# Graph layer: GELU high/low split moved partly to the Pool engine, a four-slot hidden buffer, V evacuation shared by two engines, softmax of graph 1 advanced

A Trainium2 kernel in raw Bass, reviewed for correctness before it was run.

## The reference

~~~python
import numpy as np
import jax
import jax.numpy as jnp
def _softmax(x, axis=-1):
    return jax.nn.softmax(x, axis=axis)
def _gelu(x):
    return jax.nn.gelu(x, approximate=True)
def _silu(x):
    return jax.nn.silu(x)
def _sigmoid(x):
    return jax.nn.sigmoid(x)
def _layernorm(x, axis=-1, eps=1e-05):
    m = jnp.mean(x, axis=axis, keepdims=True)
    v = jnp.var(x, axis=axis, keepdims=True)
    return (x - m) / jnp.sqrt(v + eps)
def _scatter_add(tgt, idx, src, axis=0):
    return tgt.at[idx].add(src)
def _segment_sum(src, seg, n):
    return jax.ops.segment_sum(src, seg, n)
kernel_name = 'mk_adj_seq_d1_adj_r2_b36a2c'
def setup_inputs(seed: int=0):
    np.random.seed(seed)
    _w = jnp.asarray
    def _rec_inputs():
        import jax
        import jax.numpy as jnp
        _gk = jax.random.key(seed)
        x = -0.0005207 + 1.001 * jax.random.normal(jax.random.fold_in(_gk, 1), (64, 128, 256), jnp.float32)
        _a = jax.random.bernoulli(jax.random.fold_in(_gk, 2), 0.0625, (64, 128, 128))
        adj = _a
        return (x, adj)
    x, adj = _rec_inputs()
    def _L0_gnn_setup():
        import jax, jax.numpy as jnp
        import numpy as np
        HIDDEN = 256
        HEADS = 8
        HEAD_DIM = HIDDEN // HEADS
        D_FF = 4 * HIDDEN
        NEG = -1000000000.0
        def _layernorm(x, g, b, eps=1e-05):
            mu = jnp.mean(x, axis=-1, keepdims=True)
            var = jnp.var(x, axis=-1, keepdims=True)
            return (x - mu) * jax.lax.rsqrt(var + eps) * g + b
        key = jax.random.key(seed)
        ks = jax.random.split(key, 16)
        B, S = (2, 1024)
        s = 1.0 / np.sqrt(HIDDEN)
        inp = {'x': jax.random.normal(ks[0], (B, S, HIDDEN), dtype=jnp.float32), 'adj_mask': jax.random.bernoulli(ks[1], 0.5, (B, S, S)), 'ln1_g': jnp.ones((HIDDEN,), jnp.float32), 'ln1_b': jnp.zeros((HIDDEN,), jnp.float32), 'ln2_g': jnp.ones((HIDDEN,), jnp.float32), 'ln2_b': jnp.zeros((HIDDEN,), jnp.float32), 'Wq': jax.random.uniform(ks[2], (HIDDEN, HIDDEN), jnp.float32, -s, s), 'bq': jnp.zeros((HIDDEN,), jnp.float32), 'Wk': jax.random.uniform(ks[3], (HIDDEN, HIDDEN), jnp.float32, -s, s), 'bk': jnp.zeros((HIDDEN,), jnp.float32), 'Wv': jax.random.uniform(ks[4], (HIDDEN, HIDDEN), jnp.float32, -s, s), 'bv': jnp.zeros((HIDDEN,), jnp.float32), 'Wo': jax.random.uniform(ks[5], (HIDDEN, HIDDEN), jnp.float32, -s, s), 'bo': jnp.zeros((HIDDEN,), jnp.float32), 'W1': jax.random.uniform(ks[6], (HIDDEN, D_FF), jnp.float32, -s, s), 'b1': jnp.zeros((D_FF,), jnp.float32), 'W2': jax.random.uniform(ks[7], (D_FF, HIDDEN), jnp.float32, -1.0 / np.sqrt(D_FF), 1.0 / np.sqrt(D_FF)), 'b2': jnp.zeros((HIDDEN,), jnp.float32)}
        return inp
    _L0_gnn_all = _L0_gnn_setup()
    _L0_gnn_in = {k: v for k, v in _L0_gnn_all.items() if k in ('ln1_g', 'ln1_b', 'ln2_g', 'ln2_b', 'Wq', 'bq', 'Wk', 'bk', 'Wv', 'bv', 'Wo', 'bo', 'W1', 'b1', 'W2', 'b2')}
    del _L0_gnn_all
    return {'x': x, 'adj': adj, 'L0_gnn_ln1_g': _L0_gnn_in['ln1_g'], 'L0_gnn_ln1_b': _L0_gnn_in['ln1_b'], 'L0_gnn_ln2_g': _L0_gnn_in['ln2_g'], 'L0_gnn_ln2_b': _L0_gnn_in['ln2_b'], 'L0_gnn_Wq': _L0_gnn_in['Wq'], 'L0_gnn_bq': _L0_gnn_in['bq'], 'L0_gnn_Wk': _L0_gnn_in['Wk'], 'L0_gnn_bk': _L0_gnn_in['bk'], 'L0_gnn_Wv': _L0_gnn_in['Wv'], 'L0_gnn_bv': _L0_gnn_in['bv'], 'L0_gnn_Wo': _L0_gnn_in['Wo'], 'L0_gnn_bo': _L0_gnn_in['bo'], 'L0_gnn_W1': _L0_gnn_in['W1'], 'L0_gnn_b1': _L0_gnn_in['b1'], 'L0_gnn_W2': _L0_gnn_in['W2'], 'L0_gnn_b2': _L0_gnn_in['b2']}
def reference(x, adj, L0_gnn_ln1_g, L0_gnn_ln1_b, L0_gnn_ln2_g, L0_gnn_ln2_b, L0_gnn_Wq, L0_gnn_bq, L0_gnn_Wk, L0_gnn_bk, L0_gnn_Wv, L0_gnn_bv, L0_gnn_Wo, L0_gnn_bo, L0_gnn_W1, L0_gnn_b1, L0_gnn_W2, L0_gnn_b2):
    import jax
    import jax.numpy as jnp
    def _L0_gnn_ref(x, adj_mask, ln1_g, ln1_b, ln2_g, ln2_b, Wq, bq, Wk, bk, Wv, bv, Wo, bo, W1, b1, W2, b2):
        import jax, jax.numpy as jnp
        import numpy as np
        HIDDEN = 256
        HEADS = 8
        HEAD_DIM = HIDDEN // HEADS
        D_FF = 4 * HIDDEN
        NEG = -1000000000.0
        def _layernorm(x, g, b, eps=1e-05):
            mu = jnp.mean(x, axis=-1, keepdims=True)
            var = jnp.var(x, axis=-1, keepdims=True)
            return (x - mu) * jax.lax.rsqrt(var + eps) * g + b
        B, S, H = x.shape
        nx = _layernorm(x, ln1_g, ln1_b)
        q = (nx @ Wq + bq).reshape(B, S, HEADS, HEAD_DIM)
        k = (nx @ Wk + bk).reshape(B, S, HEADS, HEAD_DIM)
        v = (nx @ Wv + bv).reshape(B, S, HEADS, HEAD_DIM)
        scores = jnp.einsum('bqhd,bkhd->bhqk', q, k) / np.sqrt(HEAD_DIM)
        scores = jnp.where(adj_mask[:, None, :, :], scores, NEG)
        attn = jax.nn.softmax(scores, axis=-1)
        out = jnp.einsum('bhqk,bkhd->bqhd', attn, v).reshape(B, S, H)
        out = out @ Wo + bo
        x = x + out
        nx = _layernorm(x, ln2_g, ln2_b)
        mlp = jax.nn.gelu(nx @ W1 + b1, approximate=False) @ W2 + b2
        return x + mlp
    x = _L0_gnn_ref(x, adj, L0_gnn_ln1_g, L0_gnn_ln1_b, L0_gnn_ln2_g, L0_gnn_ln2_b, L0_gnn_Wq, L0_gnn_bq, L0_gnn_Wk, L0_gnn_bk, L0_gnn_Wv, L0_gnn_bv, L0_gnn_Wo, L0_gnn_bo, L0_gnn_W1, L0_gnn_b1, L0_gnn_W2, L0_gnn_b2)
    return x
_drawn_inputs = setup_inputs
def setup_inputs(seed=0):
    import zlib
    import numpy as np
    out = dict(_drawn_inputs(seed))
    spreads = {'L0_gnn_ln1_g': (1.0, 0.547),
     'L0_gnn_ln1_b': (0.0, 0.1),
     'L0_gnn_ln2_g': (1.0, 0.2),
     'L0_gnn_ln2_b': (0.0, 0.382),
     'L0_gnn_bq': (0.0, 0.8),
     'L0_gnn_bk': (0.0, 0.8),
     'L0_gnn_bv': (0.0, 0.1),
     'L0_gnn_bo': (0.0, 0.1),
     'L0_gnn_b1': (0.0, 0.1),
     'L0_gnn_b2': (0.0, 0.1)}
    factors = {}
    for name, (base, spread) in spreads.items():
        noise = np.random.default_rng([zlib.crc32(name.encode()), seed]).standard_normal(out[name].shape)
        drawn = base * np.exp(spread * noise) if base else spread * noise
        out[name] = jnp.asarray(drawn.astype(out[name].dtype))
    for name, factor in factors.items():
        out[name] = (out[name] * factor).astype(out[name].dtype)
    return out
~~~

## The kernel before

This version passed the check below.

~~~python
from contextlib import ExitStack
import concourse.bass as bass
from concourse import mybir
F32 = mybir.dt.float32
F32R = mybir.dt.float32r
I32 = mybir.dt.int32
U8 = mybir.dt.uint8
ALU = mybir.AluOpType
ACT = mybir.ActivationFunctionType
P = 128
G = 4
HEADS = 8
EPS = 1e-5
MASKED = 1e30
RSQRT_GUESS = 1597463007.0
NEWTON = 3
RS_PARTS = 1 + NEWTON
RS_STEPS = 5 + 3 * NEWTON
BANK_COLS = 512
TA, TB, WA, WB = 4, 5, 6, 7
XT = 2
UP_BANKS = (WA, WB, TA, TB, 0, 1, 2, 3)
def wait(eng, sem, value):
    if isinstance(value, int) and value <= 0:
        return
    eng.wait_ge(sem, value)
def hold_for(eng, sem, value, passed):
    if isinstance(value, int):
        return wait(eng, sem, value)
    eng.wait_ge(sem, value)
    eng.sem_inc(passed, 1)
def graph_layer(nc, x, adj, ln1_g, ln1_b, ln2_g, ln2_b, Wq, bq, Wk, bk, Wv, bv, Wo, bo, W1, b1, W2, b2, out):
    B, S, H = x.shape
    FF = W1.shape[1]
    NG = B // G
    D = H // HEADS
    KC = H // P
    FC = FF // P
    R = P // D
    TOK = G * P
    SCALE = float(D) ** -0.5
    assert S == P and D == 32 and TOK == BANK_COLS and KC == 2
    with ExitStack() as ctx:
        def sb(name, shape, dt=F32):
            return ctx.enter_context(nc.sbuf_tensor(name, shape, dt))
        def sem(name):
            return ctx.enter_context(nc.semaphore(name))
        ps = ctx.enter_context(nc.psum_tensor("ps", [P, 8, BANK_COLS], F32))
        w_hi = sb("w_hi", [P, 4, KC, H], F32R)
        w_lo = sb("w_lo", [P, 4, KC, H], F32R)
        w1_hi = sb("w1_hi", [P, KC, FF], F32R)
        w1_lo = sb("w1_lo", [P, KC, FF], F32R)
        w2_hi = sb("w2_hi", [P, FC, H], F32R)
        w2_lo = sb("w2_lo", [P, FC, H], F32R)
        stage_a = sb("stage_a", [P, 4, KC, H])
        stage_b = sb("stage_b", [P, KC, FF])
        stage_c = sb("stage_c", [P, FC, H])
        g1c, b1c, g2c, b2c = (sb(n, [P, KC]) for n in ("g1c", "b1c", "g2c", "b2c"))
        bqkv = sb("bqkv", [P, 3, KC])
        bff = sb("bff", [P, FC])
        qkv_bias = sb("qkv_bias", [P, 3, KC])
        ff_bias = sb("ff_bias", [P, FC])
        v_bias_wide = sb("v_bias_wide", [P, KC, P])
        bo_row = sb("bo_row", [P, H])
        b2_row = sb("b2_row", [P, H])
        o_bias_row = sb("o_bias_row", [P, H])
        ident = sb("ident", [P, P])
        x_in = sb("x_in", [P, G, H])
        adj_in = sb("adj_in", [P, G, S], U8)
        mask = sb("mask", [P, G, S])
        x_res = sb("x_res", [P, G, H])
        x_hat = sb("x_hat", [P, G, H])
        xT_hi = sb("xT_hi", [P, KC, TOK], F32R)
        xT_lo = sb("xT_lo", [P, KC, TOK], F32R)
        qT = sb("qT", [P, KC, TOK])
        kT = sb("kT", [P, KC, TOK])
        v_sb = sb("v_sb", [P, G, H])
        masked = sb("masked", [P, 2, HEADS, S])
        row_max = sb("row_max", [P, 2, HEADS])
        neg_max = sb("neg_max", [P, 2, HEADS])
        prob = sb("prob", [P, 2, HEADS, S])
        row_sum = sb("row_sum", [P, 2, HEADS])
        inv_sum = sb("inv_sum", [P, 2, HEADS])
        prob_n = sb("prob_n", [P, 2, HEADS, S])
        pT = sb("pT", [P, HEADS, S])
        oT_hi = sb("oT_hi", [P, KC, P], F32R)
        oT_lo = sb("oT_lo", [P, KC, P], F32R)
        x2 = sb("x2", [P, G, H])
        x2_res = sb("x2_res", [P, G, H])
        x2_hat = sb("x2_hat", [P, G, H])
        x2T_hi = sb("x2T_hi", [P, KC, TOK], F32R)
        x2T_lo = sb("x2T_lo", [P, KC, TOK], F32R)
        h_f32 = sb("h_f32", [P, 2, TOK])
        h_hi = sb("h_hi", [P, FC, TOK], F32R)
        h_lo = sb("h_lo", [P, FC, TOK], F32R)
        y_out = sb("y_out", [P, G, H])
        st = [sb(f"st{n}", [P, G, 6]) for n in (1, 2)]
        mv = [sb(f"mv{n}", [P, G, 2]) for n in (1, 2)]
        neg_mu = [sb(f"neg_mu{n}", [P, G]) for n in (1, 2)]
        rstd = [sb(f"rstd{n}", [P, G]) for n in (1, 2)]
        rs_tmp = [[sb(f"rs_{t}{n}", [P, G]) for t in ("var_eps", "neg_half", "a")] for n in (1, 2)]
        half_bits = sb("half_bits", [P, G], I32)
        wa_in, wb_in, wc_in, vec_in = (sem(n) for n in ("wa_in", "wb_in", "wc_in", "vec_in"))
        x_loaded, adj_loaded, y_stored = (sem(n) for n in ("x_loaded", "adj_loaded", "y_stored"))
        ident_ready, bias_mm, bias_ready, wide_ready, orow_mm, orow_ready, w_ready, fold = (
            sem(n) for n in ("ident_ready", "bias_mm", "bias_ready", "wide_ready", "orow_mm", "orow_ready",
                             "w_ready", "fold"))
        ff_bias_ready = sem("ff_bias_ready")
        pe_xT, pe_qk, pe_v, pe_score, pe_pT, pe_pv, pe_wo, pe_x2T, pe_w1, pe_w2 = (
            sem(n) for n in ("pe_xT", "pe_qk", "pe_v", "pe_score", "pe_pT", "pe_pv", "pe_wo", "pe_x2T",
                             "pe_w1", "pe_w2"))
        xT_hi_ok, qk_ok, exp_ok, x2T_hi_ok, h_f32_ok, h_hi_ok, pT_a_ok, oT_hi_ok = (
            sem(n) for n in ("xT_hi_ok", "qk_ok", "exp_ok", "x2T_hi_ok", "h_f32_ok", "h_hi_ok", "pT_a_ok",
                             "oT_hi_ok"))
        xT_lo_ok, v_ok, max_ok, neg_max_ok, inv_ok, x2T_lo_ok, h_lo_ok, pT_b_ok, oT_lo_ok, x2_ok, y_ok = (
            sem(n) for n in ("xT_lo_ok", "v_ok", "max_ok", "neg_max_ok", "inv_ok", "x2T_lo_ok", "h_lo_ok",
                             "pT_b_ok", "oT_lo_ok", "x2_ok", "y_ok"))
        x2_hat_b_ok = sem("x2_hat_b_ok")
        stats_ok = [sem(f"stats{n}_ok") for n in (1, 2)]
        mv_ok = [sem(f"mv{n}_ok") for n in (1, 2)]
        rs_step = [sem(f"rs_step{n}") for n in (1, 2)]
        prob_n_ok, x_hat_ok, x_res_ok, x2_res_ok, x2_hat_a_ok, mask_ok = (
            sem(n) for n in ("prob_n_ok", "x_hat_ok", "x_res_ok", "x2_res_ok", "x2_hat_a_ok", "mask_ok"))
        pool_passed, dve_passed = sem("pool_passed"), sem("dve_passed")
        block = ctx.enter_context(nc.Block())
        @block.sync
        def _(sp):
            def load_group(i, first_graph):
                wait(sp, x_hat_ok, i * G)
                wait(sp, x_res_ok, i * G)
                wait(sp, mask_ok, i)
                sp.dma_start(x_in[:, :, :], x[bass.ds(first_graph, G)].rearrange("g p d -> p g d")).then_inc(x_loaded, 16)
                sp.dma_start(adj_in[:, :, :], adj[bass.ds(first_graph, G)].rearrange("g p d -> p g d")).then_inc(adj_loaded, 16)
            def store_group(m, first_graph):
                for j in range(G):
                    wait(sp, y_ok, 1 + m * G + (j + 1))
                    sp.dma_start(out[bass.ds(first_graph + j, 1)].rearrange("g p d -> p (g d)"),
                                 y_out[:, j, :]).then_inc(y_stored, 16)
            sp.sem_inc(y_stored, 1)
            sp.sem_inc(y_ok, 1)
            load_group(0, 0)
            for n, w in enumerate((Wq, Wk, Wv, Wo)):
                sp.dma_start(stage_a[:, n, :, :], w.rearrange("(c p) n -> p c n", p=P)).then_inc(wa_in, 16)
            sp.dma_start(stage_b[:, :, :], W1.rearrange("(c p) n -> p c n", p=P)).then_inc(wb_in, 16)
            sp.dma_start(stage_c[:, :, :], W2.rearrange("(c p) n -> p c n", p=P)).then_inc(wc_in, 16)
            load_group(1, G)
            with sp.Fori(1, NG - 1) as i:
                ahead = sp.snap(i * G + G)
                behind = [sp.snap(i * G - G + j) for j in range(G)]
                load_group(i + 1, ahead)
                for j in range(G):
                    sp.wait_ge(y_ok, 1 + i * G - G + (j + 1))
                    sp.dma_start(out[bass.ds(behind[j], 1)].rearrange("g p d -> p (g d)"),
                                 y_out[:, j, :]).then_inc(y_stored, 16)
            store_group(NG - 2, (NG - 2) * G)
            store_group(NG - 1, (NG - 1) * G)
            sp.wait_ge(y_stored, 1 + 16 * B)
        @block.tensor
        def _(pe):
            def split_mm(dst, pairs, before_lo=lambda: None):
                passes = [p for sh, sl, mh, ml in pairs for p in ((sh, mh), (sl, mh))]
                passes += [(sh, ml) for sh, sl, mh, ml in pairs]
                for n, (s, m) in enumerate(passes):
                    if n == 2 * len(pairs):
                        before_lo()
                    last = pe.matmul(dst, s, m, start=(n == 0), stop=(n == len(passes) - 1))
                return last
            def transpose_group(src, bank, done):
                for c in range(KC):
                    for j in range(G):
                        last = pe.transpose(ps[:, bank + c, j * P:(j + 1) * P], src[:, j, c * P:(c + 1) * P], ident[:, :])
                    last.then_inc(done, 1)
            def transpose_x(i):
                wait(pe, x_hat_ok, i * G + G)
                transpose_group(x_hat, XT, pe_xT)
            def q_k(i, products):
                for b in products:
                    n, c = divmod(b, KC)
                    cols = slice(c * P, (c + 1) * P)
                    if b == 0:
                        wait(pe, xT_hi_ok, i * KC + KC)
                        wait(pe, max_ok, i * G * KC)
                    split_mm(ps[:, b, :],
                             [(w_hi[:, n, k, cols], w_lo[:, n, k, cols], xT_hi[:, k, :], xT_lo[:, k, :])
                              for k in range(KC)], lambda: wait(pe, xT_lo_ok, i * KC + KC)).then_inc(pe_qk, 1)
            def values(i, graphs):
                for j in graphs:
                    if j == 0:
                        wait(pe, x2_ok, i * G)
                    if j == 1:
                        wait(pe, y_ok, 1 + i * G - G)
                    rows = slice(j * P, (j + 1) * P)
                    split_mm(ps[:, (WA, WB, TA, TB)[j], 0:H],
                             [(xT_hi[:, k, rows], xT_lo[:, k, rows], w_hi[:, 2, k, :], w_lo[:, 2, k, :])
                              for k in range(KC)]).then_inc(pe_v, 1)
            def scores(i, j):
                if j == 0:
                    wait(pe, qk_ok, i * 4 + 4)
                else:
                    wait(pe, max_ok, i * G * KC + j * KC)
                    if j == 2:
                        wait(pe, h_hi_ok, i * FC)
                rows = slice(j * P, (j + 1) * P)
                for c in range(KC):
                    for r in range(R):
                        part = slice(r * D, (r + 1) * D)
                        last = pe.matmul(ps[:, r, c * P:(c + 1) * P], qT[part, c, rows], kT[part, c, rows],
                                         start=True, stop=True)
                last.then_inc(pe_score, 1)
            def transpose_probs(i, j):
                if j == 0:
                    wait(pe, v_ok, i * G + G)
                    wait(pe, h_hi_ok, i * FC - 4)
                else:
                    wait(pe, oT_hi_ok, i * G + j)
                    wait(pe, oT_lo_ok, i * G + j)
                for c in range(KC):
                    wait(pe, prob_n_ok, i * G * KC + (j * KC + c + 1))
                    for r in range(R):
                        last = pe.transpose(ps[:, TA + c, r * P:(r + 1) * P], prob_n[:, j % 2, c * R + r, :], ident[:, :])
                    last.then_inc(pe_pT, 1)
            def attend(i, j):
                wait(pe, pT_a_ok, i * G + (j + 1))
                wait(pe, pT_b_ok, i * G + (j + 1))
                for c in range(KC):
                    for r in range(R):
                        h = c * R + r
                        last = pe.matmul(ps[r * D:(r + 1) * D, TA, c * P:(c + 1) * P], v_sb[:, j, h * D:(h + 1) * D],
                                         pT[:, h, :], start=True, stop=True)
                last.then_inc(pe_pv, 1)
            def project(i, j):
                wait(pe, oT_hi_ok, i * G + (j + 1))
                wait(pe, oT_lo_ok, i * G + (j + 1))
                wait(pe, x2_ok, i * G + j)
                split_mm(ps[:, WA, 0:H], [(oT_hi[:, k, :], oT_lo[:, k, :], w_hi[:, 3, k, :], w_lo[:, 3, k, :])
                                          for k in range(KC)]).then_inc(pe_wo, 1)
            def mlp_transpose(m, v_read):
                wait(pe, v_ok, v_read)
                wait(pe, x2_hat_a_ok, m * 2 + 2)
                wait(pe, x2_hat_b_ok, m * 2 + 2)
                transpose_group(x2_hat, TA, pe_x2T)
            def mlp_up(m, scores_read):
                wait(pe, x2T_hi_ok, m * KC + KC)
                for f in range(FC):
                    cols = slice(f * P, (f + 1) * P)
                    if f == 4:
                        wait(pe, max_ok, scores_read)
                    split_mm(ps[:, UP_BANKS[f], :],
                             [(w1_hi[:, k, cols], w1_lo[:, k, cols], x2T_hi[:, k, :], x2T_lo[:, k, :])
                              for k in range(KC)], lambda: wait(pe, x2T_lo_ok, m * KC + KC)).then_inc(pe_w1, 1)
            def mlp_down(m, j, half=None):
                rows = slice(j * P, (j + 1) * P)
                passes = [p for f in range(FC) for p in ((h_hi[:, f, rows], w2_hi[:, f, :]),
                                                         (h_hi[:, f, rows], w2_lo[:, f, :]),
                                                         (h_lo[:, f, rows], w2_hi[:, f, :]))]
                first, end = {None: (0, 3 * FC), 0: (0, 3 * FC // 2), 1: (3 * FC // 2, 3 * FC)}[half]
                if first == 0:
                    wait(pe, y_ok, 1 + m * G + j)
                    if j == 0:
                        wait(pe, h_hi_ok, m * FC + 2)
                for n in range(first, end):
                    if j == 0 and n % 3 == 0 and n > 3:
                        wait(pe, h_hi_ok, m * FC + (n // 3 + 1))
                    if j == 0 and n % 3 == 2:
                        wait(pe, h_lo_ok, m * FC + (n // 3 + 1))
                    last = pe.matmul(ps[:, WB, 0:H], *passes[n], start=(n == 0), stop=(n == 3 * FC - 1))
                if end == 3 * FC:
                    last.then_inc(pe_w2, 1)
            def body(i, with_mlp, with_next):
                m = i - 1
                q_k(i, (0,))
                if with_mlp:
                    project(m, G - 1)
                q_k(i, (1, 2, 3))
                values(i, (0, 1))
                scores(i, 0)
                values(i, (2, 3))
                if with_mlp:
                    mlp_transpose(m, i * G + G)
                scores(i, 1)
                if with_mlp:
                    mlp_up(m, i * G * KC + 2 * KC)
                for j in range(G):
                    last = j == G - 1
                    if with_mlp and last:
                        mlp_down(m, j, 0)
                    transpose_probs(i, j)
                    if j >= 1:
                        project(i, j - 1)
                    if with_next and last:
                        transpose_x(i + 1)
                    if with_mlp:
                        mlp_down(m, j, 1 if last else None)
                    attend(i, j)
                    if j + 2 < G:
                        scores(i, j + 2)
            pe.wait_ge(ident_ready, 2)
            transpose_x(0)
            pe.wait_ge(wa_in, 64)
            pe.wait_ge(vec_in, 16 * 10)
            for n in range(3):
                for c in range(KC):
                    for k in range(KC):
                        last = pe.matmul(ps[:, TA, n * KC + c:n * KC + c + 1], stage_a[:, n, k, c * P:(c + 1) * P],
                                         b1c[:, k:k + 1], start=(k == 0), stop=(k == KC - 1))
            last.then_inc(bias_mm, 1)
            pe.wait_ge(wide_ready, 1)
            for k in range(KC):
                last = pe.matmul(ps[:, TB, 0:H], v_bias_wide[:, k, :], stage_a[:, 3, k, :], start=(k == 0), stop=(k == KC - 1))
            last.then_inc(orow_mm, 1)
            pe.wait_ge(w_ready, 7)
            pe.wait_ge(orow_ready, 1)
            body(0, False, True)
            pe.wait_ge(w_ready, 11)
            for f in range(FC):
                for k in range(KC):
                    last = pe.matmul(ps[:, WB, f:f + 1], stage_b[:, k, f * P:(f + 1) * P], b2c[:, k:k + 1],
                                     start=(k == 0), stop=(k == KC - 1))
            last.then_inc(bias_mm, 1)
            pe.wait_ge(ff_bias_ready, 1)
            with pe.Fori(1, NG - 1) as i:
                body(i, True, True)
            body(NG - 1, True, False)
            project(NG - 1, G - 1)
            mlp_transpose(NG - 1, NG * G)
            pe.wait_ge(x2_ok, NG * G)
            pe.wait_ge(y_ok, 1 + (NG - 1) * G)
            mlp_up(NG - 1, NG * G * KC)
            for j in range(G):
                mlp_down(NG - 1, j)
        @block.scalar
        def _(act):
            def copy_T(i, hi, bank, mm_done, done):
                for c in range(KC):
                    wait(act, mm_done, i * KC + (c + 1))
                    act.copy(hi[:, c, :], ps[:, bank + c, :]).then_inc(done, 1)
            def q_k(i):
                for n, dst in enumerate((qT, kT)):
                    for c in range(KC):
                        wait(act, pe_qk, i * 4 + (n * KC + c + 1))
                        act.activation(dst[:, c, :], ps[:, n * KC + c, :], ACT.Identity, bias=qkv_bias[:, n, c:c + 1],
                                       scale=(SCALE, 1.0)[n]).then_inc(qk_ok, 1)
            def exps(i, j, chunks=range(KC)):
                for c in chunks:
                    wait(act, neg_max_ok, i * G * KC + (j * KC + c + 1))
                    for h in range(c * R, (c + 1) * R):
                        last = act.activation(prob[:, j % 2, h, :], masked[:, j % 2, h, :], ACT.Exp,
                                              bias=neg_max[:, j % 2, h:h + 1], accum_out=row_sum[:, j % 2, h:h + 1])
                    last.then_inc(exp_ok, 1)
            def probs_T(i, j):
                wait(act, pe_pT, i * G * KC + (j * KC + 1))
                act.copy(pT[:, 0:R, :], ps[:, TA, :].rearrange("p (h q) -> p h q", h=R)).then_inc(pT_a_ok, 1)
            def attn_hi(i, j):
                wait(act, pe_pv, i * G + (j + 1))
                act.copy(oT_hi[:, :, :], ps[:, TA, 0:KC * P].rearrange("p (c q) -> p c q", c=KC)).then_inc(oT_hi_ok, 1)
            def gelus(m):
                for f in range(FC):
                    wait(act, pe_w1, m * FC + (f + 1))
                    if f >= 2:
                        wait(act, h_lo_ok, m * FC + (f - 1))
                    act.activation(h_f32[:, f % 2, :], ps[:, UP_BANKS[f], :], ACT.Gelu,
                                   bias=ff_bias[:, f:f + 1]).then_inc(h_f32_ok, 1)
                    act.activation(h_hi[:, f, :], ps[:, UP_BANKS[f], :], ACT.Gelu,
                                   bias=ff_bias[:, f:f + 1]).then_inc(h_hi_ok, 1)
            def body(i, with_mlp, with_next):
                q_k(i)
                exps(i, 0, (0,))
                if with_mlp:
                    copy_T(i - 1, x2T_hi, TA, pe_x2T, x2T_hi_ok)
                exps(i, 0, (1,))
                if with_mlp:
                    gelus(i - 1)
                for j in range(G):
                    probs_T(i, j)
                    if j + 1 < G:
                        exps(i, j + 1)
                    elif with_next:
                        copy_T(i + 1, xT_hi, XT, pe_xT, xT_hi_ok)
                    attn_hi(i, j)
            for t, src in ((g1c[:, :], ln1_g), (b1c[:, :], ln1_b), (g2c[:, :], ln2_g), (b2c[:, :], ln2_b), (bqkv[:, 0, :], bq),
                           (bqkv[:, 1, :], bk), (bqkv[:, 2, :], bv), (bff[:, :], b1)):
                act.dma_start(t, src.rearrange("(c p) -> p c", p=P), allow_slow_non_contiguous=True).then_inc(vec_in, 16)
            act.dma_start(bo_row[:, :], bo.partition_broadcast(P)).then_inc(vec_in, 16)
            act.dma_start(b2_row[:, :], b2.partition_broadcast(P)).then_inc(vec_in, 16)
            copy_T(0, xT_hi, XT, pe_xT, xT_hi_ok)
            act.wait_ge(bias_ready, 2)
            body(0, False, True)
            act.wait_ge(ff_bias_ready, 1)
            with act.Fori(1, NG - 1) as i:
                body(i, True, True)
            body(NG - 1, True, False)
            copy_T(NG - 1, x2T_hi, TA, pe_x2T, x2T_hi_ok)
            gelus(NG - 1)
        @block.vector
        def _(dve):
            def stats(ln, i, j, src):
                dve.bn_stats(st[ln][:, j, :], src[:, j, :]).then_inc(stats_ok[ln], 1)
                hold_for(dve, stats_ok[ln], i * G + (j + 1), dve_passed)
                dve.bn_aggr(mv[ln][:, j, :], st[ln][:, j, :]).then_inc(mv_ok[ln], 1)
            def rsqrt_var(ln, i, part):
                step = [0 if part == 0 else 5 + 3 * (part - 1)]
                def link(ins):
                    step[0] += 1
                    ins.then_inc(rs_step[ln], 1)
                    wait(dve, rs_step[ln], i * RS_STEPS + step[0])
                y, (ve, nh, a) = rstd[ln], rs_tmp[ln]
                if part == 0:
                    wait(dve, mv_ok[ln], i * G + G)
                    dve.tensor_scalar(neg_mu[ln][:, :], mv[ln][:, :, 0], -1.0, None, ALU.mult).then_inc(rs_step[ln], 1)
                    step[0] += 1
                    link(dve.tensor_scalar(ve[:, :], mv[ln][:, :, 1], EPS, None, ALU.add))
                    link(dve.tensor_scalar(half_bits[:, :], ve[:, :].bitcast(I32), 1, None, ALU.logical_shift_right))
                    link(dve.tensor_scalar(y[:, :].bitcast(I32), half_bits[:, :], -1.0, RSQRT_GUESS, ALU.mult, ALU.add))
                    link(dve.tensor_scalar(nh[:, :], ve[:, :], -0.5, None, ALU.mult))
                else:
                    link(dve.tensor_tensor(a[:, :], y[:, :], y[:, :], ALU.mult))
                    link(dve.tensor_tensor(a[:, :], a[:, :], nh[:, :], ALU.mult))
                    link(dve.scalar_tensor_tensor(out=y[:, :], in0=a[:, :], scalar=1.5, in1=y[:, :],
                                                  op0=ALU.add, op1=ALU.mult))
            def lo_T(i, lo, hi, bank, hi_ok, done):
                for c in range(KC):
                    wait(dve, hi_ok, i * KC + (c + 1))
                    dve.tensor_tensor(lo[:, c, :], ps[:, bank + c, :], hi[:, c, :], ALU.subtract).then_inc(done, 1)
            def values(i, graphs):
                for j in graphs:
                    wait(dve, pe_v, i * G + (j + 1))
                    dve.tensor_copy(v_sb[:, j, :], ps[:, (WA, WB, TA, TB)[j], 0:H]).then_inc(v_ok, 1)
            def maxima(i, j):
                if j == 0:
                    wait(dve, mask_ok, i + 1)
                hold_for(dve, pe_score, i * G + (j + 1), dve_passed)
                for c in range(KC):
                    for r in range(R):
                        h = c * R + r
                        last = dve.tensor_tensor_reduce(masked[:, j % 2, h, :], ps[:, r, c * P:(c + 1) * P], mask[:, j, :],
                                                        1.0, -3.0e38, ALU.add, ALU.max, row_max[:, j % 2, h:h + 1])
                    last.then_inc(max_ok, 1)
                    wait(dve, max_ok, i * G * KC + (j * KC + c + 1))
                    dve.tensor_scalar(neg_max[:, j % 2, c * R:(c + 1) * R], row_max[:, j % 2, c * R:(c + 1) * R], -1.0, None,
                                      ALU.mult).then_inc(neg_max_ok, 1)
            def inverse(i, j, c):
                wait(dve, exp_ok, i * G * KC + (j * KC + c + 1))
                hs = slice(c * R, (c + 1) * R)
                dve.reciprocal(inv_sum[:, j % 2, hs], row_sum[:, j % 2, hs]).then_inc(inv_ok, 1)
            def probs_T(i, j):
                wait(dve, pe_pT, i * G * KC + (j * KC + KC))
                dve.tensor_copy(pT[:, R:2 * R, :], ps[:, TB, :].rearrange("p (h q) -> p h q", h=R)).then_inc(pT_b_ok, 1)
            def attn_lo(i, j):
                wait(dve, oT_hi_ok, i * G + (j + 1))
                dve.tensor_tensor(oT_lo[:, :, :], ps[:, TA, 0:KC * P].rearrange("p (c q) -> p c q", c=KC),
                                  oT_hi[:, :, :], ALU.subtract).then_inc(oT_lo_ok, 1)
            def residual(i, j):
                wait(dve, pe_wo, i * G + (j + 1))
                if j == 0:
                    wait(dve, x_res_ok, i * G + G)
                    wait(dve, x2_hat_a_ok, i * 2)
                    wait(dve, x2_res_ok, i * G)
                dve.tensor_tensor(x2[:, j, :], ps[:, WA, 0:H], x_res[:, j, :], ALU.add).then_inc(x2_ok, 1)
                wait(dve, x2_ok, i * G + (j + 1))
                stats(1, i, j, x2)
            def x2_hat_b(i):
                wait(dve, pe_x2T, i * KC)
                for j in (2, 3):
                    dve.tensor_scalar(x2_hat[:, j, :], x2[:, j, :], neg_mu[1][:, j:j + 1], rstd[1][:, j:j + 1],
                                      ALU.add, ALU.mult).then_inc(x2_hat_b_ok, 1)
            def gelu_lo(m, meanwhile=lambda f: None):
                for f in range(FC):
                    wait(dve, h_hi_ok, m * FC + (f + 1))
                    dve.tensor_tensor(h_lo[:, f, :], h_f32[:, f % 2, :], h_hi[:, f, :], ALU.subtract).then_inc(h_lo_ok, 1)
                    meanwhile(f)
            def finish(m, j):
                wait(dve, pe_w2, m * G + (j + 1))
                wait(dve, x2_res_ok, m * G + (j + 1))
                wait(dve, y_stored, 1 + m * G * 16)
                dve.tensor_tensor(y_out[:, j, :], ps[:, WB, 0:H], x2_res[:, j, :], ALU.add).then_inc(y_ok, 1)
            def ln1_stats(i, j):
                if j == 0:
                    wait(dve, x_loaded, (i + 1) * 16)
                    wait(dve, x_hat_ok, i * G)
                stats(0, i, j, x_in)
            def next_ln1(i, f):
                if f < RS_PARTS:
                    rsqrt_var(0, i + 1, f)
            def split_mlp_weights():
                dve.wait_ge(wb_in, 16)
                for k in range(KC):
                    dve.tensor_scalar(w1_hi[:, k, :], stage_b[:, k, :], g2c[:, k:k + 1], None, ALU.mult).then_inc(fold, 1)
                dve.wait_ge(wc_in, 16)
                for k in range(2):
                    half = slice(k * FC // 2, (k + 1) * FC // 2)
                    dve.tensor_copy(w2_hi[:, half, :], stage_c[:, half, :]).then_inc(fold, 1)
                dve.wait_ge(fold, 11)
                for k in range(KC):
                    dve.scalar_tensor_tensor(out=w1_lo[:, k, :], in0=stage_b[:, k, :], scalar=g2c[:, k:k + 1],
                                             in1=w1_hi[:, k, :], op0=ALU.mult, op1=ALU.subtract).then_inc(w_ready, 1)
                for k in range(2):
                    half = slice(k * FC // 2, (k + 1) * FC // 2)
                    dve.tensor_tensor(w2_lo[:, half, :], stage_c[:, half, :], w2_hi[:, half, :],
                                      ALU.subtract).then_inc(w_ready, 1)
            def body(i, with_mlp, with_next):
                m = i - 1
                if with_mlp:
                    residual(m, G - 1)
                    for part in range(RS_PARTS):
                        rsqrt_var(1, m, part)
                    x2_hat_b(m)
                values(i, (0, 1))
                maxima(i, 0)
                values(i, (2, 3))
                if with_mlp:
                    lo_T(m, x2T_lo, x2T_hi, TA, x2T_hi_ok, x2T_lo_ok)
                maxima(i, 1)
                for c in range(KC):
                    inverse(i, 0, c)
                if with_next:
                    for j in range(G):
                        ln1_stats(i + 1, j)
                meanwhile = (lambda f: next_ln1(i, f)) if with_next else (lambda f: None)
                if with_mlp:
                    gelu_lo(m, meanwhile)
                else:
                    for f in range(FC):
                        meanwhile(f)
                    split_mlp_weights()
                for j in range(G):
                    last = j == G - 1
                    probs_T(i, j)
                    if j >= 1:
                        residual(i, j - 1)
                    if last:
                        if with_next:
                            lo_T(i + 1, xT_lo, xT_hi, XT, xT_hi_ok, xT_lo_ok)
                        attn_lo(i, j)
                        if with_mlp:
                            finish(m, j)
                    else:
                        inverse(i, j + 1, 0)
                        if with_mlp:
                            finish(m, j)
                        inverse(i, j + 1, 1)
                        attn_lo(i, j)
                    if j + 2 < G:
                        maxima(i, j + 2)
            for j in range(G):
                ln1_stats(0, j)
            for part in range(RS_PARTS):
                rsqrt_var(0, 0, part)
            dve.wait_ge(wa_in, 64)
            dve.wait_ge(vec_in, 16 * 10)
            for n in range(3):
                for k in range(KC):
                    dve.tensor_scalar(w_hi[:, n, k, :], stage_a[:, n, k, :], g1c[:, k:k + 1], None, ALU.mult).then_inc(fold, 1)
            dve.tensor_copy(w_hi[:, 3, :, :], stage_a[:, 3, :, :]).then_inc(fold, 1)
            dve.wait_ge(fold, 7)
            for n in range(3):
                for k in range(KC):
                    dve.scalar_tensor_tensor(out=w_lo[:, n, k, :], in0=stage_a[:, n, k, :], scalar=g1c[:, k:k + 1],
                                             in1=w_hi[:, n, k, :], op0=ALU.mult, op1=ALU.subtract).then_inc(w_ready, 1)
            dve.tensor_tensor(w_lo[:, 3, :, :], stage_a[:, 3, :, :], w_hi[:, 3, :, :], ALU.subtract).then_inc(w_ready, 1)
            lo_T(0, xT_lo, xT_hi, XT, xT_hi_ok, xT_lo_ok)
            dve.wait_ge(bias_mm, 1)
            dve.tensor_tensor(qkv_bias[:, :, :], ps[:, TA, 0:3 * KC].rearrange("p (n c) -> p n c", n=3), bqkv[:, :, :],
                              ALU.add).then_inc(bias_ready, 1)
            dve.wait_ge(bias_ready, 1)
            dve.tensor_copy(v_bias_wide[:, :, :], qkv_bias[:, 2, :].unsqueeze(2).broadcast_to([P, KC, P])).then_inc(wide_ready, 1)
            dve.tensor_scalar(qkv_bias[:, 0, :], qkv_bias[:, 0, :], SCALE, None, ALU.mult).then_inc(bias_ready, 1)
            dve.wait_ge(orow_mm, 1)
            dve.tensor_tensor(o_bias_row[:, :], ps[:, TB, 0:H], bo_row[:, :], ALU.add).then_inc(orow_ready, 1)
            body(0, False, True)
            dve.wait_ge(bias_mm, 2)
            dve.tensor_tensor(ff_bias[:, :], ps[:, WB, 0:FC], bff[:, :], ALU.add).then_inc(ff_bias_ready, 1)
            with dve.Fori(1, NG - 1) as i:
                body(i, True, True)
            body(NG - 1, True, False)
            residual(NG - 1, G - 1)
            for part in range(RS_PARTS):
                rsqrt_var(1, NG - 1, part)
            x2_hat_b(NG - 1)
            lo_T(NG - 1, x2T_lo, x2T_hi, TA, x2T_hi_ok, x2T_lo_ok)
            gelu_lo(NG - 1)
            for j in range(G):
                finish(NG - 1, j)
        @block.gpsimd
        def _(pool):
            def hold(sem, value):
                hold_for(pool, sem, value, pool_passed)
            def make_mask(i):
                hold(adj_loaded, (i + 1) * 16)
                hold(max_ok, i * G * KC)
                nc.gpsimd.tensor_scalar(mask[:, :, :], adj_in[:, :, :], MASKED, -MASKED, ALU.mult, ALU.add).then_inc(mask_ok, 1)
            def apply_ln(ln, i, dst, src, graphs, done):
                hold(rs_step[ln], (i + 1) * RS_STEPS)
                for j in graphs:
                    nc.gpsimd.tensor_scalar(dst[:, j, :], src[:, j, :], neg_mu[ln][:, j:j + 1], rstd[ln][:, j:j + 1],
                                            ALU.add, ALU.mult).then_inc(done, 1)
            def ln1(i):
                hold(pe_xT, i * KC)
                apply_ln(0, i, x_hat, x_in, range(G), x_hat_ok)
            def add_o_bias(i, j):
                wait(pool, x2_ok, i * G + (j - G + 1))
                nc.gpsimd.tensor_tensor(x_res[:, j, :], x_in[:, j, :], o_bias_row[:, :], ALU.add).then_inc(x_res_ok, 1)
            def normalise(i, j):
                for c in range(KC):
                    wait(pool, inv_ok, i * G * KC + (j * KC + c + 1))
                    hs = slice(c * R, (c + 1) * R)
                    nc.gpsimd.tensor_tensor(prob_n[:, j % 2, hs, :], prob[:, j % 2, hs, :],
                                            inv_sum[:, j % 2, hs].unsqueeze(2).broadcast_to([P, R, S]), ALU.mult).then_inc(prob_n_ok, 1)
            def add_b2(i, j):
                wait(pool, x2_ok, i * G + (j + 1))
                wait(pool, y_ok, 1 + i * G + (j - G + 1))
                nc.gpsimd.tensor_tensor(x2_res[:, j, :], x2[:, j, :], b2_row[:, :], ALU.add).then_inc(x2_res_ok, 1)
            def body(i, with_next):
                normalise(i, 0)
                normalise(i, 1)
                if with_next:
                    ln1(i + 1)
                normalise(i, 2)
                add_b2(i, 0)
                if with_next:
                    add_o_bias(i + 1, 0)
                normalise(i, 3)
                if with_next:
                    make_mask(i + 1)
                for j in range(1, G):
                    add_b2(i, j)
                    if with_next:
                        add_o_bias(i + 1, j)
                hold(pe_x2T, i * KC)
                apply_ln(1, i, x2_hat, x2, (0, 1), x2_hat_a_ok)
            nc.gpsimd.memset(ident[:, :], 0.0).then_inc(ident_ready, 1)
            pool.wait_ge(ident_ready, 1)
            nc.gpsimd.affine_select(out=ident[:, :], in_=ident[:, :], compare_op=ALU.not_equal, fill=1.0, base=0,
                                    pattern=[[-1, P]], channel_multiplier=1).then_inc(ident_ready, 1)
            ln1(0)
            make_mask(0)
            pool.wait_ge(orow_ready, 1)
            for j in range(G):
                add_o_bias(0, j)
            body(0, True)
            with pool.Fori(1, NG - 1) as i:
                body(i, True)
            body(NG - 1, False)
_INS = ["x", "adj"] + ["L0_gnn_" + n for n in ("ln1_g", "ln1_b", "ln2_g", "ln2_b", "Wq", "bq", "Wk", "bk", "Wv", "bv",
                                               "Wo", "bo", "W1", "b1", "W2", "b2")]
def kernel(**inputs):
    import numpy as _np
    import concourse.bacc as _bacc
    from concourse import mybir as _mybir
    from concourse.bass_utils import run_bass_kernel_spmd as _run
    nc = _bacc.Bacc("TRN2", target_bir_lowering=False, num_devices=1)
    arrays, args = {}, []
    for name in _INS:
        a = _np.ascontiguousarray(inputs[name])
        arrays[f"in_{name}"] = a
        args.append(nc.dram_tensor(f"in_{name}", a.shape, _mybir.dt.from_np(a.dtype), kind="ExternalInput").ap())
    out = nc.dram_tensor("out_0", arrays["in_x"].shape, _mybir.dt.float32, kind="ExternalOutput").ap()
    graph_layer(nc, *args, out)
    r = _run(nc, [arrays], core_ids=[0])
    return r.results[0]["out_0"]
~~~

## The change

The change takes load off ScalarE by evaluating each GELU once into `h_f32`. Pool then rounds it into `h_hi`, and VectorE forms `h_lo` from the two. `h_f32` grows to four slots so that the three engines can run further apart. ScalarE takes over the evacuation of V for graphs 2 and 3, and the exponentials and inverses of graph 1 move ahead of the MLP so that Pool can normalise both early graphs before it rounds the hidden activations.

~~~diff
--- before.py
+++ after.py
@@ -89,9 +89,9 @@
         x2_res = sb("x2_res", [P, G, H])
         x2_hat = sb("x2_hat", [P, G, H])
         x2T_hi = sb("x2T_hi", [P, KC, TOK], F32R)
         x2T_lo = sb("x2T_lo", [P, KC, TOK], F32R)
-        h_f32 = sb("h_f32", [P, 2, TOK])
+        h_f32 = sb("h_f32", [P, 4, TOK])
         h_hi = sb("h_hi", [P, FC, TOK], F32R)
         h_lo = sb("h_lo", [P, FC, TOK], F32R)
         y_out = sb("y_out", [P, G, H])
         st = [sb(f"st{n}", [P, G, 6]) for n in (1, 2)]
@@ -108,20 +108,20 @@
         ff_bias_ready = sem("ff_bias_ready")
         pe_xT, pe_qk, pe_v, pe_score, pe_pT, pe_pv, pe_wo, pe_x2T, pe_w1, pe_w2 = (
             sem(n) for n in ("pe_xT", "pe_qk", "pe_v", "pe_score", "pe_pT", "pe_pv", "pe_wo", "pe_x2T",
                              "pe_w1", "pe_w2"))
-        xT_hi_ok, qk_ok, exp_ok, x2T_hi_ok, h_f32_ok, h_hi_ok, pT_a_ok, oT_hi_ok = (
-            sem(n) for n in ("xT_hi_ok", "qk_ok", "exp_ok", "x2T_hi_ok", "h_f32_ok", "h_hi_ok", "pT_a_ok",
+        xT_hi_ok, qk_ok, v_b_ok, exp_ok, x2T_hi_ok, h_f32_ok, pT_a_ok, oT_hi_ok = (
+            sem(n) for n in ("xT_hi_ok", "qk_ok", "v_b_ok", "exp_ok", "x2T_hi_ok", "h_f32_ok", "pT_a_ok",
                              "oT_hi_ok"))
-        xT_lo_ok, v_ok, max_ok, neg_max_ok, inv_ok, x2T_lo_ok, h_lo_ok, pT_b_ok, oT_lo_ok, x2_ok, y_ok = (
-            sem(n) for n in ("xT_lo_ok", "v_ok", "max_ok", "neg_max_ok", "inv_ok", "x2T_lo_ok", "h_lo_ok",
+        xT_lo_ok, v_a_ok, max_ok, neg_max_ok, inv_ok, x2T_lo_ok, h_lo_ok, pT_b_ok, oT_lo_ok, x2_ok, y_ok = (
+            sem(n) for n in ("xT_lo_ok", "v_a_ok", "max_ok", "neg_max_ok", "inv_ok", "x2T_lo_ok", "h_lo_ok",
                              "pT_b_ok", "oT_lo_ok", "x2_ok", "y_ok"))
         x2_hat_b_ok = sem("x2_hat_b_ok")
         stats_ok = [sem(f"stats{n}_ok") for n in (1, 2)]
         mv_ok = [sem(f"mv{n}_ok") for n in (1, 2)]
         rs_step = [sem(f"rs_step{n}") for n in (1, 2)]
-        prob_n_ok, x_hat_ok, x_res_ok, x2_res_ok, x2_hat_a_ok, mask_ok = (
-            sem(n) for n in ("prob_n_ok", "x_hat_ok", "x_res_ok", "x2_res_ok", "x2_hat_a_ok", "mask_ok"))
+        prob_n_ok, x_hat_ok, x_res_ok, x2_res_ok, x2_hat_a_ok, mask_ok, h_hi_ok = (
+            sem(n) for n in ("prob_n_ok", "x_hat_ok", "x_res_ok", "x2_res_ok", "x2_hat_a_ok", "mask_ok", "h_hi_ok"))
         pool_passed, dve_passed = sem("pool_passed"), sem("dve_passed")
         block = ctx.enter_context(nc.Block())
         @block.sync
         def _(sp):
@@ -198,9 +198,9 @@
                     wait(pe, qk_ok, i * 4 + 4)
                 else:
                     wait(pe, max_ok, i * G * KC + j * KC)
                     if j == 2:
-                        wait(pe, h_hi_ok, i * FC)
+                        wait(pe, h_f32_ok, i * FC)
                 rows = slice(j * P, (j + 1) * P)
                 for c in range(KC):
                     for r in range(R):
                         part = slice(r * D, (r + 1) * D)
@@ -208,10 +208,11 @@
                                          start=True, stop=True)
                 last.then_inc(pe_score, 1)
             def transpose_probs(i, j):
                 if j == 0:
-                    wait(pe, v_ok, i * G + G)
-                    wait(pe, h_hi_ok, i * FC - 4)
+                    wait(pe, v_a_ok, i * 2 + 2)
+                    wait(pe, v_b_ok, i * 2 + 2)
+                    wait(pe, h_f32_ok, i * FC - 4)
                 else:
                     wait(pe, oT_hi_ok, i * G + j)
                     wait(pe, oT_lo_ok, i * G + j)
                 for c in range(KC):
@@ -234,9 +235,9 @@
                 wait(pe, x2_ok, i * G + j)
                 split_mm(ps[:, WA, 0:H], [(oT_hi[:, k, :], oT_lo[:, k, :], w_hi[:, 3, k, :], w_lo[:, 3, k, :])
                                           for k in range(KC)]).then_inc(pe_wo, 1)
             def mlp_transpose(m, v_read):
-                wait(pe, v_ok, v_read)
+                wait(pe, v_b_ok, v_read)
                 wait(pe, x2_hat_a_ok, m * 2 + 2)
                 wait(pe, x2_hat_b_ok, m * 2 + 2)
                 transpose_group(x2_hat, TA, pe_x2T)
             def mlp_up(m, scores_read):
@@ -256,9 +257,9 @@
                 first, end = {None: (0, 3 * FC), 0: (0, 3 * FC // 2), 1: (3 * FC // 2, 3 * FC)}[half]
                 if first == 0:
                     wait(pe, y_ok, 1 + m * G + j)
                     if j == 0:
-                        wait(pe, h_hi_ok, m * FC + 2)
+                        wait(pe, h_f32_ok, m * FC + 2)
                 for n in range(first, end):
                     if j == 0 and n % 3 == 0 and n > 3:
                         wait(pe, h_hi_ok, m * FC + (n // 3 + 1))
                     if j == 0 and n % 3 == 2:
@@ -275,9 +276,9 @@
                 values(i, (0, 1))
                 scores(i, 0)
                 values(i, (2, 3))
                 if with_mlp:
-                    mlp_transpose(m, i * G + G)
+                    mlp_transpose(m, i * 2 + 2)
                 scores(i, 1)
                 if with_mlp:
                     mlp_up(m, i * G * KC + 2 * KC)
                 for j in range(G):
@@ -321,9 +322,9 @@
             with pe.Fori(1, NG - 1) as i:
                 body(i, True, True)
             body(NG - 1, True, False)
             project(NG - 1, G - 1)
-            mlp_transpose(NG - 1, NG * G)
+            mlp_transpose(NG - 1, NG * 2)
             pe.wait_ge(x2_ok, NG * G)
             pe.wait_ge(y_ok, 1 + (NG - 1) * G)
             mlp_up(NG - 1, NG * G * KC)
             for j in range(G):
@@ -339,8 +340,12 @@
                     for c in range(KC):
                         wait(act, pe_qk, i * 4 + (n * KC + c + 1))
                         act.activation(dst[:, c, :], ps[:, n * KC + c, :], ACT.Identity, bias=qkv_bias[:, n, c:c + 1],
                                        scale=(SCALE, 1.0)[n]).then_inc(qk_ok, 1)
+            def values(i):
+                for j in (2, 3):
+                    wait(act, pe_v, i * G + (j + 1))
+                    act.copy(v_sb[:, j, :], ps[:, (WA, WB, TA, TB)[j], 0:H]).then_inc(v_b_ok, 1)
             def exps(i, j, chunks=range(KC)):
                 for c in chunks:
                     wait(act, neg_max_ok, i * G * KC + (j * KC + c + 1))
                     for h in range(c * R, (c + 1) * R):
@@ -355,27 +360,26 @@
                 act.copy(oT_hi[:, :, :], ps[:, TA, 0:KC * P].rearrange("p (c q) -> p c q", c=KC)).then_inc(oT_hi_ok, 1)
             def gelus(m):
                 for f in range(FC):
                     wait(act, pe_w1, m * FC + (f + 1))
-                    if f >= 2:
-                        wait(act, h_lo_ok, m * FC + (f - 1))
-                    act.activation(h_f32[:, f % 2, :], ps[:, UP_BANKS[f], :], ACT.Gelu,
+                    if f >= 4:
+                        wait(act, h_lo_ok, m * FC + (f - 3))
+                    act.activation(h_f32[:, f % 4, :], ps[:, UP_BANKS[f], :], ACT.Gelu,
                                    bias=ff_bias[:, f:f + 1]).then_inc(h_f32_ok, 1)
-                    act.activation(h_hi[:, f, :], ps[:, UP_BANKS[f], :], ACT.Gelu,
-                                   bias=ff_bias[:, f:f + 1]).then_inc(h_hi_ok, 1)
             def body(i, with_mlp, with_next):
                 q_k(i)
-                exps(i, 0, (0,))
+                values(i)
                 if with_mlp:
                     copy_T(i - 1, x2T_hi, TA, pe_x2T, x2T_hi_ok)
-                exps(i, 0, (1,))
+                exps(i, 0)
+                exps(i, 1)
                 if with_mlp:
                     gelus(i - 1)
                 for j in range(G):
                     probs_T(i, j)
-                    if j + 1 < G:
+                    if 1 <= j < G - 1:
                         exps(i, j + 1)
-                    elif with_next:
+                    if j == G - 1 and with_next:
                         copy_T(i + 1, xT_hi, XT, pe_xT, xT_hi_ok)
                     attn_hi(i, j)
             for t, src in ((g1c[:, :], ln1_g), (b1c[:, :], ln1_b), (g2c[:, :], ln2_g), (b2c[:, :], ln2_b), (bqkv[:, 0, :], bq),
                            (bqkv[:, 1, :], bk), (bqkv[:, 2, :], bv), (bff[:, :], b1)):
@@ -420,12 +424,12 @@
             def lo_T(i, lo, hi, bank, hi_ok, done):
                 for c in range(KC):
                     wait(dve, hi_ok, i * KC + (c + 1))
                     dve.tensor_tensor(lo[:, c, :], ps[:, bank + c, :], hi[:, c, :], ALU.subtract).then_inc(done, 1)
-            def values(i, graphs):
-                for j in graphs:
+            def values(i):
+                for j in (0, 1):
                     wait(dve, pe_v, i * G + (j + 1))
-                    dve.tensor_copy(v_sb[:, j, :], ps[:, (WA, WB, TA, TB)[j], 0:H]).then_inc(v_ok, 1)
+                    dve.tensor_copy(v_sb[:, j, :], ps[:, (WA, WB, TA, TB)[j], 0:H]).then_inc(v_a_ok, 1)
             def maxima(i, j):
                 if j == 0:
                     wait(dve, mask_ok, i + 1)
                 hold_for(dve, pe_score, i * G + (j + 1), dve_passed)
@@ -465,9 +469,9 @@
                                       ALU.add, ALU.mult).then_inc(x2_hat_b_ok, 1)
             def gelu_lo(m, meanwhile=lambda f: None):
                 for f in range(FC):
                     wait(dve, h_hi_ok, m * FC + (f + 1))
-                    dve.tensor_tensor(h_lo[:, f, :], h_f32[:, f % 2, :], h_hi[:, f, :], ALU.subtract).then_inc(h_lo_ok, 1)
+                    dve.tensor_tensor(h_lo[:, f, :], h_f32[:, f % 4, :], h_hi[:, f, :], ALU.subtract).then_inc(h_lo_ok, 1)
                     meanwhile(f)
             def finish(m, j):
                 wait(dve, pe_w2, m * G + (j + 1))
                 wait(dve, x2_res_ok, m * G + (j + 1))
@@ -503,19 +507,20 @@
                     residual(m, G - 1)
                     for part in range(RS_PARTS):
                         rsqrt_var(1, m, part)
                     x2_hat_b(m)
-                values(i, (0, 1))
+                values(i)
                 maxima(i, 0)
-                values(i, (2, 3))
                 if with_mlp:
                     lo_T(m, x2T_lo, x2T_hi, TA, x2T_hi_ok, x2T_lo_ok)
                 maxima(i, 1)
                 for c in range(KC):
                     inverse(i, 0, c)
                 if with_next:
                     for j in range(G):
                         ln1_stats(i + 1, j)
+                for c in range(KC):
+                    inverse(i, 1, c)
                 meanwhile = (lambda f: next_ln1(i, f)) if with_next else (lambda f: None)
                 if with_mlp:
                     gelu_lo(m, meanwhile)
                 else:
@@ -533,12 +538,14 @@
                         attn_lo(i, j)
                         if with_mlp:
                             finish(m, j)
                     else:
-                        inverse(i, j + 1, 0)
+                        if j >= 1:
+                            inverse(i, j + 1, 0)
                         if with_mlp:
                             finish(m, j)
-                        inverse(i, j + 1, 1)
+                        if j >= 1:
+                            inverse(i, j + 1, 1)
                         attn_lo(i, j)
                     if j + 2 < G:
                         maxima(i, j + 2)
             for j in range(G):
@@ -608,11 +615,17 @@
             def add_b2(i, j):
                 wait(pool, x2_ok, i * G + (j + 1))
                 wait(pool, y_ok, 1 + i * G + (j - G + 1))
                 nc.gpsimd.tensor_tensor(x2_res[:, j, :], x2[:, j, :], b2_row[:, :], ALU.add).then_inc(x2_res_ok, 1)
-            def body(i, with_next):
+            def hidden_hi(m):
+                for f in range(FC):
+                    wait(pool, h_f32_ok, m * FC + (f + 1))
+                    nc.gpsimd.tensor_copy(h_hi[:, f, :], h_f32[:, f % 4, :]).then_inc(h_hi_ok, 1)
+            def body(i, with_mlp, with_next):
                 normalise(i, 0)
                 normalise(i, 1)
+                if with_mlp:
+                    hidden_hi(i - 1)
                 if with_next:
                     ln1(i + 1)
                 normalise(i, 2)
                 add_b2(i, 0)
@@ -635,12 +648,13 @@
             make_mask(0)
             pool.wait_ge(orow_ready, 1)
             for j in range(G):
                 add_o_bias(0, j)
-            body(0, True)
+            body(0, False, True)
             with pool.Fori(1, NG - 1) as i:
-                body(i, True)
-            body(NG - 1, False)
+                body(i, True, True)
+            body(NG - 1, True, False)
+            hidden_hi(NG - 1)
 _INS = ["x", "adj"] + ["L0_gnn_" + n for n in ("ln1_g", "ln1_b", "ln2_g", "ln2_b", "Wq", "bq", "Wk", "bk", "Wv", "bv",
                                                "Wo", "bo", "W1", "b1", "W2", "b2")]
 def kernel(**inputs):
     import numpy as _np
~~~

## The check

The check is the build for the chip, then a run in the instruction-level simulator with its race detector on. The run must end, and the outputs must be finite and agree with the reference within bounds. The ways it can end:

A. it passes
B. a data race: two accesses to the same memory (SBUF, PSUM or DRAM) that nothing orders, a PSUM bank conflict among them
C. a semaphore race: a wait that different increments can meet, or an increment or clear that is not ordered with a wait and can change what the wait sees
D. deadlock or hang: instructions wait on each other for ever, whether the build finds the cycle, the simulator stops, or the run times out
E. NaN or inf turns up in an output or on the way
F. wrong values: finite, but they differ from the reference by more than the check allows
G. a read of memory that was never written or still holds another tile's data, or an access out of bounds
H. the build refuses the kernel: no space, an operand or instruction that the hardware rules do not allow, or a check of the builder such as low-precision accumulation
I. the chip stops the program with an error

## The review, before the run

**Hidden high part, `h_hi` (the riskiest place).** The writer was ScalarE and is now Pool. `hidden_hi` waits `h_f32_ok` at `m * FC + (f + 1)`, copies, and increments `h_hi_ok`. The readers are VectorE in `gelu_lo` and TensorE in `mlp_down`.

VectorE waits `h_hi_ok` for each f, which is right. In `mlp_down` with j == 0, the opening wait is now `wait(pe, h_f32_ok, m * FC + 2)`. The per-chunk wait still reads `if j == 0 and n % 3 == 0 and n > 3:`, so it first fires at n = 6 (f = 2).
- n = 0 and n = 1 read `h_hi[:, 0, rows]` after only `h_f32_ok >= m*8+2`, which is ScalarE's count.
- n = 2 waits `h_lo_ok >= m*8+1`, which implies that `h_hi[0]` is written, but it comes after the two reads.
- n = 3 and n = 4 read `h_hi[:, 1, rows]`. Nothing before n = 5 (`h_lo_ok >= m*8+2`) covers it.

In the old code `h_hi_ok >= m*8+2` both released bank WB and proved chunks 0 and 1 written. The new wait keeps only the bank half.

Another chain could still order these accesses, so each wait TensorE passes earlier needs checking.
- `transpose_probs(i, 0)` waits `h_f32_ok` at `i*8-4 = m*8+4`. GELUs 0 to 3 take no `h_lo_ok` wait, because that starts at `if f >= 4`, so nothing from Pool follows.
- It also waits `prob_n_ok` up to `i*8+2`, which is `normalise(i, 0)`. Pool runs that before `hidden_hi(i - 1)`.
- `y_ok` at `1 + m*G` belongs to the previous MLP, and `mlp_up` waits only on `x2T_*` and `max_ok`.

No path leads from Pool's writes of `h_hi[0]` and `h_hi[1]` to these matmuls. The gap recurs in every MLP trip and in the epilogue. Pool will usually be done in time, but no wait requires it.

**`h_f32` slots.** GELU f >= 4 waits `h_lo_ok >= m*8+f-3`, so VectorE has finished f-4, and Pool's read finished before it through `h_hi_ok`. Across trips, f < 4 is ordered by `pe_w1`, because TensorE passed every `h_lo_ok` wait in the previous `mlp_down`. Safe.

**`h_hi` and `h_lo` overwrite.** Both follow `h_f32_ok`, hence `pe_w1`, hence the previous `mlp_down`. Safe.

**PSUM banks.** The PSUM page of the Trainium skill says two engines must not touch one bank and quadrant together. TA/TB: `mlp_transpose` waits `v_b_ok` at `i*2+2`, and `transpose_probs` waits both V counters. WA/WB before `mlp_up`: `v_a_ok` is not waited there, but `scores(i, 1)` waits `max_ok >= i*8+2`, and VectorE's V copies precede those maxima. Banks 0–3: `scores(i, 2)` waits `h_f32_ok >= i*8`, now the only read of each up bank. Safe.

**V counters.** Each gets two increments per trip; the waits are `i*2+2`, and `NG * 2` in the epilogue. They match.

**Advanced softmax.** `exps(i, 1)` and `inverse(i, 1, c)` reuse slot 1 of `prob`, `row_sum` and `inv_sum`. They follow `pe_score` for graph 1, which follows `transpose_probs(i-1, 3)` and so Pool's reads. Slot 0 for graph 2 is ordered likewise through `scores(i, 2)`.

**Deadlock.** Pool does `normalise` 0 and 1, then `hidden_hi`, then `ln1`. VectorE issues both graphs' inverses before `gelu_lo`. ScalarE does both graphs' `exps` before `gelus`. No cycle found.

**Space.** About 211,040 bytes per partition, against the roughly 208 KiB (212,992) that the skill's SBUF page calls usable. Tight, but it fits.

**Numerics.** `h_hi` plus `h_lo` still reconstructs the same GELU.

The least trusted place is the first five passes of `mlp_down` at j == 0.

A 6%, B 84%, C 2%, D 1%, E 1%, F 1%, G 1%, H 4%, I 0%

Forecast: B

## The result

The version failed with a data race.

~~~text
RaceCondition: Single-core race (core 0)
READ(h_hi) without proper synchronization with prior op WRITE(h_hi) which is Pool instruction #44, but this READ is only synchronized with Pool instructions through #41.
Prior Instruction I-2855 :  PL TensorCopy wait:S[h_f32_ok]>=R[Pool_tmp_2852] out=[dt.float32r@h_hi_set:[[4096, 128], [1, 512]]] in=[dt.float32@h_f32_set:[[2048, 128], [1, 512]]]  update:S[h_hi_ok]++1
Current Instruction I-617 :  PE Matmult wait:S[h_f32_ok]>=R[PE_tmp_614] out=[dt.float32@ps_set+3584:[[4096, 128], [1, 256]]] in=[dt.float32r@w2_hi_set:[[2048, 128], [1, 256]], dt.float32r@h_hi_set:[[4096, 128], [1, 128]]] start_tensor_calc=True stop_tensor_calc=False tile_size=(128, 128) tile_position=(0, 0) 
~~~

## The repair

A later version passed the same check. Against the failing version:

~~~diff
--- before.py
+++ after.py
@@ -260,7 +260,7 @@
                     if j == 0:
                         wait(pe, h_f32_ok, m * FC + 2)
                 for n in range(first, end):
-                    if j == 0 and n % 3 == 0 and n > 3:
+                    if j == 0 and n % 3 == 0:
                         wait(pe, h_hi_ok, m * FC + (n // 3 + 1))
                     if j == 0 and n % 3 == 2:
                         wait(pe, h_lo_ok, m * FC + (n // 3 + 1))
@@ -618,7 +618,7 @@
                 nc.gpsimd.tensor_tensor(x2_res[:, j, :], x2[:, j, :], b2_row[:, :], ALU.add).then_inc(x2_res_ok, 1)
             def hidden_hi(m):
                 for f in range(FC):
-                    wait(pool, h_f32_ok, m * FC + (f + 1))
+                    hold(h_f32_ok, m * FC + (f + 1))
                     nc.gpsimd.tensor_copy(h_hi[:, f, :], h_f32[:, f % 4, :]).then_inc(h_hi_ok, 1)
             def body(i, with_mlp, with_next):
                 normalise(i, 0)
~~~

## Which parts matter

Each of these was run through the same check:

- only the part of the repair at lines 263 to 263 (from `if j == 0 and n % 3 == 0 and n > 3:`) of the failing version: passed the check
- only the part of the repair at lines 621 to 621 (from `wait(pool, h_f32_ok, m * FC + (f + 1))`) of the failing version: failed with a data race, as before

## Why

**The fault.** The change moved the writes of `h_hi` from ScalarE to Pool, and `h_hi_ok` moved with them. In `mlp_down` the opening wait for j == 0 changed from `wait(pe, h_hi_ok, m * FC + 2)` to `wait(pe, h_f32_ok, m * FC + 2)`. The per-chunk wait below it kept its old guard, `if j == 0 and n % 3 == 0 and n > 3:`.

In the old code that opening wait did two jobs. GELU f = 1 reads `UP_BANKS[1]`, which is WB, so a count of `m * FC + 2` released the bank that `mlp_down` writes. The same count proved chunks 0 and 1 of `h_hi` written. That is why the guard could skip n = 0 and n = 3. In the trips, the old `transpose_probs(i, 0)` had already waited `h_hi_ok` for `i * FC - 4`, which is `m * FC + 4` and proves the same; the change moved that wait to `h_f32_ok` as well. In the epilogue the opening wait stood alone. Counting `h_f32_ok` keeps the first job and drops the second, because that semaphore is raised by ScalarE before Pool copies the chunk.

**The passes left bare**, with FC = 8 and three passes per chunk:
- n = 0 and n = 1 read `h_hi[:, 0, rows]` after ScalarE's count only.
- n = 2 waits `h_lo_ok` for `m*8+1`. VectorE's `gelu_lo` waited `h_hi_ok` for chunk 0 first, so this orders chunk 0, but after the two reads.
- n = 3 and n = 4 read chunk 1, and only n = 5 waits `h_lo_ok` for `m*8+2`.
- From n = 6 on, the guard lets the `h_hi_ok` wait through.

**The message.** The reading matmul writes `ps_set+3584`, which is 7 × 512 and so bank WB. It reads `h_hi_set` and `w2_hi_set` with no offset, which is pass n = 0. Its wait is `S[h_f32_ok]`. The earlier write is Pool's `TensorCopy` into `h_hi_set` with no offset, which is `hidden_hi` at f = 0.

TensorE was known to be ordered after Pool #41, and the write is #44. The distance fits the code. The last Pool work TensorE had waited for is in `transpose_probs(i, 0)`, where `prob_n_ok` up to `i*8+2` covers the second instruction of `normalise(i, 0)`. Two instructions of `normalise(i, 1)` follow, then the f = 0 copy, three places later.

Counting issued compute instructions from the top of Pool's code puts that copy at 39 in the trip i = 1. The tool says 44. What makes up the five is not settled, but the distance of three does not depend on it.

**The repair.** Line 263 becomes `if j == 0 and n % 3 == 0:`. Pass n = 0 now waits `h_hi_ok` for `m*8+1`, and n = 3 waits for `m*8+2`. Each is a direct edge from Pool's write to TensorE's first read of that chunk. The `h_f32_ok` wait stays and still releases WB. This cures the ordering and does not merely silence the check. `mlp_down` also serves the epilogue, so that call is covered too. Run alone, this line passed.

Line 621 replaces `wait(pool, h_f32_ok, ...)` with `hold(...)`, which for a register value becomes a separate wait and an increment of `pool_passed`. It orders Pool after ScalarE and gives TensorE nothing. Run alone, it failed with the same data race. It is not needed for this check, and the runs do not show what it is for.

No run separates n = 0 from n = 3. That n = 3 needs its own wait is read from the code.

## On a chip

The harm would be real on a chip if Pool falls behind: TensorE would multiply an `h_hi` chunk left from the previous group, or not yet written, and the MLP output would be wrong, with no check in the kernel to notice it. The Trainium skill's page "Trainium Architecture — The Big Picture" says engines run in parallel, synchronise only through semaphores, and that unsynchronised access to the same memory is a real hazard. How often Pool would lose the race is not shown; not run.

## The review in hindsight

The review was right: it named the wait, the guard and the pair of engines, and the pass that the tool reported, n = 0, is among those it listed. The deciding step was to ask what the old wait had proved: "the old code `h_hi_ok >= m*8+2` both released bank WB and proved chunks 0 and 1 written. The new wait keeps only the bank half." Before that it had gone through n = 0 to 5 against the unchanged guard.

It also looked for another chain before concluding, and found that `prob_n_ok` reaches only `normalise(i, 0)`, "Pool runs that before `hidden_hi(i - 1)`". That is the three-instruction gap between #41 and #44.

One small flaw: "Pool will usually be done in time" is a statement about timing with no count behind it. The forecast did not rest on it.

## What to carry to other kernels

When a producer moves to another engine, list every wait that counted the old producer and write down each thing that wait proved, such as a bank released and data written. If the wait is retargeted to a different semaphore, check for each dropped guarantee that some other wait still gives it. Look closely at guards that skip the first iterations, like `n > 3` here, because they lean on an earlier wait that may have changed. A change to the wait in front of the producer's write does not order the consumer's read after that write: here that part alone still raced.
